# A change to a kernel

A Trainium2 kernel in raw Bass. Each change is traced through the code before it is run; then its result is given, and at the end why.

## The kernel

This version passes the check below. Parts that the changes do not touch are left out, as marked.

~~~python
from contextlib import ExitStack
import concourse.bass as bass
from concourse import mybir
ALU = mybir.AluOpType
ACT = mybir.ActivationFunctionType
F32 = mybir.dt.float32
BF16 = mybir.dt.bfloat16
I32 = mybir.dt.int32
U32 = mybir.dt.uint32
X = mybir.AxisListType.X
P = 128
MASKED_L0 = -1.0e22
MASKED_L1 = -1.0e30
EPS = 1e-5
LN_EXP_SET = "natural_log_exp_and_others"
EXP_SET = "exp_and_others"
NO_TOKEN = 1 << 20
def flamingo_gated_blocks(nc, a, out):
    B, S, D = a["x"].shape
    HEADS = 16
    HD = D // HEADS
    E0, F0, _ = a["L0_ffn_TW1"].shape
    FC = F0 // P
    RO = P // E0
    E1, _, F1X2 = a["L1_ffn_gate_up_proj"].shape
    F1 = F1X2 // 2
    C1 = F1 // P
    assert S == P and D == P and B == 8 and HD * HEADS == D
    SCALE = float(D) ** -0.5
    HG = 4
    HB = HD + 1
    VAL_STEP = P + HB
    UB = HEADS // HG
    UNITS = UB * B
    TILES = B * S // P + E1 - 1
    MAX_INNER = (TILES - 2) // 4
    MIN_INNER = 2
    LOADED = 4 * MAX_INNER + 5
    ROW = D + 1
    RECORD = ROW + D
    ctx = ExitStack()
    with ctx:
        def sb(name, shape, dt=F32):
            return ctx.enter_context(nc.sbuf_tensor(name, shape, dt))
        def ps(name, n=1):
            return ctx.enter_context(nc.psum_tensor(name, [P, 512 * n], F32))
        score_banks = [ps(f"bank{i}") for i in range(3)]
        pair_T = ps("pair_T", 2)
        bank = score_banks + [pair_T[:, 0:512], pair_T[:, 512:1024]] + [ps(f"bank{i}") for i in range(5, 8)]
        sorted_rows = nc.dram_tensor("sorted_rows", (LOADED * P, RECORD), F32, kind="Internal").ap()
        x = sb("x", [P, B, D])
        c = sb("c", [P, B, D])
        early = sb("early", [P, 35, P])
        mask_i = early[:, 0:8, :].bitcast(I32)
        pad_i = early[:, 8:16, :].bitcast(I32)
        w_raw = early[:, 16:35, :]
        mW2T = early[:, 0:32, :].rearrange("p (b c) (q r) -> p b c q r", b=B, r=RO)
        w_t = sb("w_t", [P, 19, P])
        WO, GW1, WK, WV, W1, W2, WQ, WG, WU, WD = 0, 1, 2, 3, 4, 8, 12, 13, 15, 17
        w_small = sb("w_small", [P, 2, P])
        gate2T = sb("gate2T", [P, E0])
        routerT = sb("routerT", [P, E1])
        b_out = sb("b_out", [P, D])
# ... lines 64 to 69 left out
        b_1 = sb("b_1", [P, FC])
        b_g2 = sb("b_g2", [E0, 1])
        tb1 = sb("tb1", [E0, F0])
        tb2 = sb("tb2", [E0 + 1, D])
        tw1 = sb("tw1", [P, F0 // RO, D])
        tw2 = sb("tw2", [P, D // RO, F0])
        gate_up = sb("gate_up", [P, E1, 2 * F1])
        down = sb("down", [P, E1, C1, D])
        ident = sb("ident", [P, P])
        ident_b = sb("ident_b", [P, P], BF16)
        before = sb("before", [P, P], BF16)
        ones_b = sb("ones_b", [P, P], BF16)
        head_of = sb("head_of", [P, HEADS])
        quad_of = sb("quad_of", [P, HG])
        same_row = sb("same_row", [P, RO])
        spread = sb("spread", [E0, P])
        eps = sb("eps", [P, 1])
        minus_half = sb("minus_half", [P, 1])
        empty_row = sb("empty_row", [P, RECORD])
        expert_no = sb("expert_no", [P, E1])
        expert_low = sb("expert_low", [P, E1])
# ... lines 91 to 117 left out
        h_sum = sb("h_sum", [P, B])
        gT = sb("gT", [E0, B])
        g_rows = sb("g_rows", [E0 + 1, B, P])
        g_col = sb("g_col", [P, B])
        g_mix = sb("g_mix", [P, B, RO])
        mb1 = sb("mb1", [P, FC, B])
        uT = tw1[:, :, :].rearrange("p (b c) t -> p b c t", b=B)
        q1T = [sb(f"q1T{i}", [P, P]) for i in range(2)]
        p1 = c
# ... lines 127 to 139 left out
        end_tile = sb("end_tile", [P, E1])
        tmp_te = sb("tmp_te", [P, LOADED, E1])
        tile_expert_f = sb("tile_expert_f", [P, LOADED])
        tile_expert = sb("tile_expert", [P, LOADED], I32)
        inner_i = sb("inner_i", [P, 1], I32)
        slot_i = sb("slot_i", [P, B], I32)
        x_rows = sb("x_rows", [P, B, RECORD])
        sharedT = tw1[:, 0:C1 * B, :].rearrange("p (c b) t -> p c b t", b=B)
        silu_sh = [tw1[:, 16 + 4 * i:20 + 4 * i, :].rearrange("p c t -> p (c t)") for i in range(4)]
        tail = tw2[:, :, :].rearrange("p q (c t) -> p (q c) t", t=P)
        xs_T = [tail[:, i, :] for i in range(2)]
        silu_g = [tail[:, 2 + 2 * i:4 + 2 * i, :].rearrange("p c t -> p (c t)") for i in range(2)]
        act_T = [tail[:, 6 + 2 * i:8 + 2 * i, :] for i in range(2)]
        y_out = [tail[:, 10 + i, :] for i in range(4)]
        w_tile = [tail[:, 14 + 4 * i:18 + 4 * i, :] for i in range(2)]
        sorted_in = early[:, :, :].rearrange("p c t -> p (c t)")[:, 0:LOADED * ROW].rearrange("p (t r) -> p t r", r=ROW)
        LOADS = [(0, 2), (2, 5), (5, LOADED)]
        acc_in = keys2
        ACC_LOADS = [(0, 2), (2, 6), (6, LOADED)]
        OUT_BANKS = (7, 2, 3, 6)
        SHARED = [(0, 0, 0, 1), (1, 0, 2, 3), (0, 1, 4, 5), (1, 1, 0, 1)]
        xs_in = [sb(f"xs_in{i}", [P, D]) for i in range(2)]
        token_of = [sb(f"token_of{i}", [P, 1], I32) for i in range(4)]
        names = """gates_loaded x_loaded0 x_loaded1 x_loaded2 c_loaded0 c_loaded1 c_loaded2 mask_loaded0 mask_loaded1 mask_turned0 mask_turned1 w_loaded small_loaded tw1_loaded tw2_loaded experts_loaded
            vector_step scalar_step pool_step
            ident_made consts_bf16 consts_made eps_made empty_made heads_made spread_made tanh_made
            bq_scaled wout_scaled x_plus_bout vh_scaled pad_copied pad_made mask_made
            var_ready rstd_ready rstd1_ready xn_written rows_T rows_T_out_v rows_T_out_s
            pre_ready pre_out_v pre_out_s keys_made vals_made
            scores max_made probs_made probs_T probs_T_out heads_out heads_T_out heads_back o_normed o_T o_T_out
            projected x1_made xn2_made xn2_T xn2_T_out gate_hidden gate_summed
            gate_out g_made g_spread g_mixed mb1_made g_rows_made mixed mixed_out hidden gelu_made ffn_out x2_made
            var3_ready rstd3_ready xn3_made xn3_T xn3_T_out q_ready q_out scores1 max1_made probs1 rden1_made probs1_T probs1_T_out
            attn1 x3_made var4_ready rstd4_ready xn4_made xn4_T xn4_T_out
            logits logit_max_made exp_made score_made one_hot_made ranks slots_made tiles_made rows_scaled rows_filled rows_sorted
            acc_loaded0 acc_loaded1 acc_loaded2
            shared_hidden shared_silu shared_act shared_out acc_made
            tiles_loaded0 tiles_loaded1 tiles_loaded2 tile_copied w_copied tile_T tile_T_out tile_gate tile_up tile_silu tile_act
            tile_y y_ready last_scattered fours_scattered scatter_begun y_scattered0 y_scattered1 y_scattered2 y_scattered3""".split()
        sem = {n: ctx.enter_context(nc.semaphore(n)) for n in names}
        y_scattered = [sem[f"y_scattered{i}"] for i in range(4)]
        block = ctx.enter_context(nc.Block())
        def as_row(v):
            return v.rearrange("(a d) -> a d", a=1)
        def as_col(v):
            return v.rearrange("(d a) -> d a", a=1)
        def vals_data(i):
            return vals[i][:, :].rearrange("p (g x) -> p g x", x=VAL_STEP)[:, :, 0:P].rearrange("p g (h e) -> p g h e", e=32)
        def vals_window(i, g, h):
            at = (g // 2) * 2 * VAL_STEP + (g % 2) * P + 32 * h
            return vals[i][:, at:at + 32]
        def heads_in(i):
            return bank[i][:, 0:2 * P].rearrange("p (k h e) -> p k h e", k=2, e=32)[:, :, :, 0:2 * HB].rearrange(
                "p k h (j e) -> p k j h e", e=HB)
        def in_bank(i, n=4):
            return bank[i][:, 0:n * P].rearrange("p (b t) -> p b t", t=P)
        PAIRS = UNITS // 2
        END = PAIRS + 5
        GROUPS = [(-1, "cT", 0, 3, "s"), (-1, "cT", 1, 4, "s"), (-1, "xn", 0, 1, "v"),
# ... lines 199 to 202 left out
                  (PAIRS + 3, "w", 4, 2, "s"), (PAIRS + 3, "w", 5, 0, "s")]
        PARTS = [(0, 1), (1, 4), (4, 8)]
        W_GROUPS = [(0, 2), (2, 4), (4, 8), (8, 12), (12, 16), (16, 19)]
        def group(what, j):
            return [g[1:3] for g in GROUPS].index((what, j))
        def pre_emptied(what, j):
            n = group(what, j)
            e = GROUPS[n][4]
            return sem["pre_out_" + e], sum(g[4] == e for g in GROUPS[:n + 1])
        def groups_at(s, engine=None):
            return [(n, *g[1:]) for n, g in enumerate(GROUPS) if g[0] == s and engine in (None, g[4])]
        def chain_row(p, offset):
            b, r = divmod(p - offset, 2)
            return b if r == 0 and 0 <= b < B else None
        HEADS_AT, BACK_AT, OUT_AT, GATE_AT = 3, 4, 5, 6
        def score_bank(u):
            return 6 if u == 3 else u % 3 if u < 3 else (u - 1) % 3
        STEPS = END
        @block.sync
        def _(sp):
            def load(dst, src, s, **kw):
                sp.dma_start(dst, src, **kw).then_inc(sem[s], 16)
            def load_x(i):
                rows = slice(*PARTS[i])
                load(x[:, rows, :], a["x"][rows].rearrange("b s d -> s b d"), f"x_loaded{i}")
            def load_mask(h):
                rows = slice(4 * h, 4 * h + 4)
                load(mask_i[:, rows, :], a["mask_Bx1xSxS2_ik1"][rows].rearrange("b o s k -> s (b o) k"),
                     f"mask_loaded{h}")
            load_x(0)
            load_mask(0)
            load_x(1)
            load_x(2)
            load_mask(1)
            for slot, name in ((WO, "L0_xattn_w_out"), (GW1, "L0_ffn_gate_w1"), (WK, "L1_xattn_Wk_w"),
                               (WV, "L1_xattn_Wv_w"), (WQ, "L1_xattn_Wq_w")):
                load(w_raw[:, slot, :], a[name], "w_loaded")
            for slot, name, n in ((W1, "L0_ffn_W1", FC), (WG, "L1_ffn_w_gate", C1), (WU, "L1_ffn_w_up", C1)):
                load(w_raw[:, slot:slot + n, :], a[name].rearrange("(c f) h -> f c h", c=n), "w_loaded")
            load(w_raw[:, W2:W2 + FC, :], a["L0_ffn_W2"].rearrange("h (c f) -> h c f", c=FC), "w_loaded")
            load(w_raw[:, WD:WD + C1, :], a["L1_ffn_w_down"].rearrange("h (c f) -> h c f", c=C1), "w_loaded")
            load(w_small[0:E0, 0, :], a["L0_ffn_gate_w2"], "w_loaded")
            load(w_small[0:E1, 1, :], a["L1_ffn_w_router"], "w_loaded")
            load(b_out[:], as_row(a["L0_xattn_b_out"]).partition_broadcast(P), "small_loaded")
            load(b_v[:], as_row(a["L1_xattn_Wv_b"]).partition_broadcast(P), "small_loaded")
            for dst, name in ((b_g1, "L0_ffn_gate_b1"), (b_q, "L1_xattn_Wq_b"), (b_k, "L1_xattn_Wk_b"),
                              (b_g2, "L0_ffn_gate_b2")):
                load(dst[:], as_col(a[name]), "small_loaded")
            load(b_1[:], a["L0_ffn_b1"].rearrange("(c f) -> f c", c=FC), "small_loaded", allow_slow_non_contiguous=True)
            load(tb1[:], a["L0_ffn_Tb1"], "small_loaded")
            load(tb2[0:E0, :], a["L0_ffn_Tb2"], "small_loaded")
            load(tb2[E0:E0 + 1, :], as_row(a["L0_ffn_b2"]), "small_loaded")
            load(pad_i, a["mask_BxS2_if1"].rearrange("(o b) k -> o b k", o=1).partition_broadcast(P), "small_loaded")
            sp.wait_ge(sem["mask_made"], 2)
            load(mask_next[32:P, 4:8, :], mask_b[0:P - 32, 4:8, :], "mask_turned1")
            load(mask_next[0:32, 4:8, :], mask_b[P - 32:P, 4:8, :], "mask_turned1")
            for e in range(E0):
                load(tw1[RO * e:RO * e + RO, :, :], a["L0_ffn_TW1"][e].rearrange("(q r) h -> r q h", r=RO), "tw1_loaded")
            for e in range(E0):
                load(tw2[RO * e:RO * e + RO, :, :], a["L0_ffn_TW2"][e].rearrange("(q r) f -> r q f", r=RO), "tw2_loaded")
            load(gate_up[:], a["L1_ffn_gate_up_proj"].rearrange("e h f -> h e f"), "experts_loaded")
            load(down[:], a["L1_ffn_down_proj"].rearrange("e (c f) h -> f e c h", c=C1), "experts_loaded")
            sp.wait_ge(sem["empty_made"], 3)
            load(sorted_rows.rearrange("(t p) r -> p t r", p=P),
                 empty_row[:, :].unsqueeze(1).to_broadcast([P, LOADED, RECORD]), "rows_filled")
            sp.wait_ge(sem["rows_sorted"], 16 * B)
            for i in range(len(LOADS)):
                lo, hi = LOADS[i]
                load(sorted_in[:, lo:hi, :], sorted_rows[lo * P:hi * P, 0:ROW].rearrange("(t p) r -> p t r", p=P),
                     f"tiles_loaded{i}")
                lo, hi = ACC_LOADS[i]
                load(acc_in[:, lo:hi, :], sorted_rows[lo * P:hi * P, ROW:RECORD].rearrange("(t p) d -> p t d", p=P),
                     f"acc_loaded{i}")
            sp.wait_ge(sem["tiles_made"], 1)
            inner = sp.value_load(inner_i[0:1, 0:1], min_val=MIN_INNER, max_val=MAX_INNER)
            for slot in y_scattered:
                sp.wait_ge(slot, 16 * inner + 16)
            sp.sem_inc(sem["fours_scattered"], 1)
            sp.wait_ge(sem["last_scattered"], 16)
        @block.gpsimd
        def _(pool):
            steps = [0]
            def step(i):
                steps[0] += 1
                i.then_inc(sem["pool_step"], 1)
                pool.wait_ge(sem["pool_step"], steps[0])
# ... lines 289 to 301 left out
            def make_vals(b):
                if b >= 2:
                    pool.wait_ge(sem["heads_out"], UB * (b - 1))
                pool.tensor_copy(vals_data(b % 2)[:, :, :, 0:HD], c[:, b, :].rearrange("p (g h d) -> p g h d", h=HG, d=HD)
                                 ).then_inc(sem["vals_made"], 1)
            def make_keys(b):
                pool.wait_ge(*pre_emptied("cT", 1 + b // 4))
                if b >= 2:
                    pool.wait_ge(sem["scores"], UB * (b - 1))
                pool.tensor_tensor(keys[b % 2], cT[:, b:b + 1, :].to_broadcast([P, HG, P]),
                                   quad_of[:, :].unsqueeze(2).to_broadcast([P, HG, P]), ALU.mult
                                   ).then_inc(sem["keys_made"], 1)
            def make_rstd(b):
                pool.wait_ge(sem["var_ready"], b + 4)
                step(pool.tensor_tensor(var_ln[:, b:b + 1], mv[:, 1, b, 1:2], eps[:], ALU.add))
                pool.tensor_tensor(rstd[:, 1, b:b + 1], var_ln[:, b:b + 1], minus_half[:], ALU.pow
                                   ).then_inc(sem["rstd1_ready"], 1)
            def first_rstd(i):
                lo, hi = PARTS[i]
                pool.wait_ge(sem["var_ready"], i + 1)
                step(pool.tensor_tensor(var_ln[:, lo:hi], mv[:, 0, lo:hi, 1], eps[:, :].to_broadcast([P, hi - lo]), ALU.add))
                pool.tensor_tensor(rstd[:, 0, lo:hi], var_ln[:, lo:hi], minus_half[:, :].to_broadcast([P, hi - lo]), ALU.pow
                                   ).then_inc(sem["rstd_ready"], 1)
            first_rstd(0)
            pool.wait_ge(sem["c_loaded0"], 16)
            make_vals(0)
            first_rstd(1)
            pool.wait_ge(sem["heads_made"], 1)
            make_keys(1)
            pool.wait_ge(sem["c_loaded1"], 16)
            make_vals(1)
            pool.wait_ge(sem["mask_loaded1"], 16)
            pool.wait_ge(sem["mask_made"], 1)
            pool.tensor_scalar(mask_b[:, 4:8, :], mask_i[:, 4:8, :], 0.0, MASKED_L0, ALU.is_equal, ALU.mult
# ... lines 336 to 338 left out
            pool.wait_ge(sem["tanh_made"], 1)
            pool.wait_ge(sem["small_loaded"], 11 * 16)
            step(pool.tensor_scalar(b_out[:], b_out[:], tgate[:, 0:1], None, ALU.mult))
            pool.tensor_scalar(b_q[:], b_q[:], SCALE, None, ALU.mult).then_inc(sem["bq_scaled"], 1)
            pool.wait_ge(sem["xn_written"], B)
            pool.tensor_tensor(x[:], x[:], b_out[:, :].unsqueeze(1).to_broadcast([P, B, D]), ALU.add
                               ).then_inc(sem["x_plus_bout"], 1)
            make_vals(2)
# ... lines 347 to 361 left out
            pool.iota(expert_low[:], [[1, E1]], base=-E1, channel_multiplier=0,
                      allow_small_or_imprecise_dtypes=True).then_inc(sem["consts_made"], 1)
            pool.iota(tile_no[:], [[1, LOADED]], base=0, channel_multiplier=0,
                      allow_small_or_imprecise_dtypes=True).then_inc(sem["consts_made"], 1)
            pool.tensor_scalar(pad_f[:], pad_i, 0.0, MASKED_L1, ALU.is_equal, ALU.mult).then_inc(sem["pad_copied"], 1)
# ... lines 367 to 370 left out
            make_rstd(1)
            pool.wait_ge(sem["c_loaded2"], 16)
            make_vals(4)
            pool.memset(empty_row[:, 0:D], 0.0).then_inc(sem["empty_made"], 1)
            pool.memset(empty_row[:, ROW:RECORD], 0.0).then_inc(sem["empty_made"], 1)
            pool.iota(empty_row[:, D:ROW].bitcast(I32), [[0, 1]], base=NO_TOKEN, channel_multiplier=0
                      ).then_inc(sem["empty_made"], 1)
            pool.iota(x_rows[:, :, D:ROW].bitcast(I32), [[P, B], [0, 1]], base=0, channel_multiplier=1
                      ).then_inc(sem["consts_made"], 1)
            for b in range(5, B):
                make_keys(b)
                make_rstd(b - 3)
                make_vals(b)
            for b in range(B - 3, B):
                make_rstd(b)
            pool.wait_ge(*pre_emptied("v", 1))
            pool.tensor_scalar(vh[:], vh[:], tgate[:, 1:2], None, ALU.mult).then_inc(sem["vh_scaled"], 1)
            pool.wait_ge(sem["g_made"], 1)
            pool.wait_ge(sem["consts_made"], 3)
            pool.tensor_copy(g_rows[0:E0, :, :], gT[:, :].unsqueeze(2).to_broadcast([E0, B, P])
                             ).then_inc(sem["g_rows_made"], 1)
            pool.wait_ge(sem["slots_made"], 1)
            pool.wait_ge(sem["rows_filled"], 16)
            for b in range(B):
                pool.wait_ge(sem["rows_scaled"], b + 1)
                pool.wait_ge(sem["acc_made"], b + 1)
                pool.indirect_dma_start(
                    out=sorted_rows, in_=x_rows[:, b, :], in_offset=None,
                    out_offset=bass.IndirectOffsetOnAxis(ap=slot_i[:, b:b + 1].bitcast(U32), axis=0)
                ).then_inc(sem["rows_sorted"], 16)
            pool.wait_ge(sem["tiles_made"], 1)
            inner = pool.value_load(inner_i[0:1, 0:1], min_val=MIN_INNER, max_val=MAX_INNER)
            def scatter_rows(k, t, done=None):
                pool.wait_ge(sem["y_ready"], 2 * t + 2)
                pool.sem_inc(sem["scatter_begun"], 1)
                pool.indirect_dma_start(
                    out=out.rearrange("b s d -> (b s) d"), in_=y_out[k], in_offset=None, bounds_check=B * S - 1,
                    oob_is_err=False,
                    out_offset=bass.IndirectOffsetOnAxis(ap=token_of[k][:, 0:1].bitcast(U32), axis=0)
                ).then_inc(done or y_scattered[k], 16)
            for k in range(4):
# ... lines 412 to 417 left out
        def _(act):
            A = nc.scalar.activation
            steps = [0]
            def step(i):
                steps[0] += 1
                i.then_inc(sem["scalar_step"], 1)
                act.wait_ge(sem["scalar_step"], steps[0])
            def inv_std(n, rows, done):
                step(A(var_ln[:, rows], mv[:, n, rows, 1], ACT.Ln, bias=eps[:, 0:1]))
                A(rstd[:, n, rows], var_ln[:, rows], ACT.Exp, scale=-0.5).then_inc(sem[done], 1)
            for i, (lo, hi) in enumerate(PARTS):
                act.dma_start(c[:, lo:hi, :], a["ctx_1024"][lo:hi].rearrange("b s d -> s b d")).then_inc(sem[f"c_loaded{i}"], 16)
            act.dma_start(gates[:, 0:2], as_row(a["g_xattn"]).partition_broadcast(P)).then_inc(sem["gates_loaded"], 16)
            act.dma_start(gates[:, 2:4], as_row(a["g_ffn"]).partition_broadcast(P)).then_inc(sem["gates_loaded"], 16)
            nc.scalar.preload_act_table_set(EXP_SET)
            def empty_groups(s):
                for n, what, j, at, e in groups_at(s, "s"):
                    act.wait_ge(sem["pre_ready"], n + 1)
                    if what == "k":
                        act.wait_ge(sem["small_loaded"], 11 * 16)
                        i = A(kT[:, 4 * j:4 * j + 4, :], in_bank(at), ACT.Identity, bias=b_k[:, 0:1])
                    elif what == "cT":
                        lo, hi = PARTS[j]
                        if j == 0:
                            act.wait_ge(sem["keys_made"], 1)
# ... lines 443 to 449 left out
            act.wait_ge(sem["mask_made"], 1)
            act.dma_start(mask_next[32:P, 0:4, :], mask_b[0:P - 32, 0:4, :]).then_inc(sem["mask_turned0"], 16)
            act.dma_start(mask_next[0:32, 0:4, :], mask_b[P - 32:P, 0:4, :]).then_inc(sem["mask_turned0"], 16)
            def exps(u):
                act.wait_ge(sem["max_made"], u + 1)
                if u >= 4:
                    act.wait_ge(sem["probs_T"], u - 3)
                for h in range(HG):
                    i = A(probs[u % 4][:, h, :], bank[score_bank(u)][:, h * P:(h + 1) * P], ACT.Exp, bias=neg_max[:, u, h:h + 1])
                i.then_inc(sem["probs_made"], 1)
            for p in range(STEPS):
# ... lines 461 to 484 left out
                if p == 0:
                    act.wait_ge(sem["gates_loaded"], 32)
                    A(tgate[:], gates[:], ACT.Tanh).then_inc(sem["tanh_made"], 1)
                empty_groups(p)
            act.wait_ge(sem["gate_out"], 1)
            A(gT[:], bank[2][0:E0, 0:B], ACT.Identity, scale=1.0 / S, bias=b_g2[:, 0:1]).then_inc(sem["g_made"], 1)
            nc.scalar.preload_act_table_set("gelu_apprx_tanh_and_others")
            act.wait_ge(sem["mb1_made"], 1)
# ... lines 493 to 499 left out
            for s in range(B + 6):
# ... lines 501 to 529 left out
                if 6 <= s:
                    b = s - 6
                    act.wait_ge(sem["xn4_T"], b + 1)
                    A(xnT[:, b, :], bank[7][:, 0:P], ACT.Copy).then_inc(sem["xn4_T_out"], 1)
            act.wait_ge(sem["logit_max_made"], 1)
            A(score[:], logit_max[:], ACT.Exp, scale=-1.0).then_inc(sem["exp_made"], 1)
            def shared_silu(i):
                act.wait_ge(sem["shared_hidden"], 2 * i + 1)
                A(silu_sh[i], bank[SHARED[i][2]][:], ACT.Silu).then_inc(sem["shared_silu"], 1)
            def scale_rows(lo, hi):
                for b in range(lo, hi):
                    A(x_rows[:, b, 0:D], xn[:, b, :], ACT.Copy, scale=score[:, b:b + 1]).then_inc(sem["rows_scaled"], 1)
            shared_silu(0)
            shared_silu(1)
            act.wait_ge(sem["score_made"], 1)
            scale_rows(0, 4)
            shared_silu(2)
            scale_rows(4, B)
            shared_silu(3)
            act.wait_ge(sem["tiles_made"], 1)
            inner = act.value_load(inner_i[0:1, 0:1], min_val=MIN_INNER, max_val=MAX_INNER)
            def tile_T_out(k, t):
                act.wait_ge(sem["tile_T"], t + 1)
                A(xs_T[k % 2], bank[k % 2][:, 0:P], ACT.Copy).then_inc(sem["tile_T_out"], 1)
            def w_copy(k, t, e):
                if t is not None:
                    act.wait_ge(sem["tile_up"], t - 1)
                A(w_tile[k % 2].rearrange("p c f -> p (c f)"),
                  gate_up[:, bass.ds(e, 1), :].rearrange("p a f -> p (a f)"), ACT.Copy).then_inc(sem["w_copied"], 1)
            def tile_silu(k, t):
                act.wait_ge(sem["tile_gate"], t + 1)
                A(silu_g[k % 2], bank[2 + k % 2][:, 0:F1], ACT.Silu).then_inc(sem["tile_silu"], 1)
            def experts_of(t, n):
                _, e = nc.values_load_multi_w_load_instructions(
                    tile_expert[0:1, bass.ds(t, n)], engines=(mybir.EngineType.Activation,), min_val=0, max_val=E1 - 1,
                    skip_runtime_bounds_check_because="a count, and clamped to the last expert where it is computed")
                return e
            def four(i, n=4):
                e = experts_of(4 * i + 3, n)
                for k in range(n):
                    t = 4 * i + k
                    w_copy(k + 3, t + 3, e[k])
                    tile_T_out(k + 3, t + 3)
                    tile_silu(k + 2, t + 2)
            act.wait_ge(sem["experts_loaded"], 32)
            e = experts_of(0, 3)
            w_copy(0, None, e[0])
            w_copy(1, None, e[1])
            tile_T_out(0, 0)
            tile_T_out(1, 1)
            tile_silu(0, 0)
            w_copy(2, 2, e[2])
            tile_T_out(2, 2)
            tile_silu(1, 1)
            four(0)
            with act.Fori(1, inner) as i:
                four(i)
            four(inner, 2)
            tile_silu(0, 4 * inner + 4)
        @block.vector
        def _(v):
            steps = [0]
            def step(i):
                steps[0] += 1
                i.then_inc(sem["vector_step"], 1)
                v.wait_ge(sem["vector_step"], steps[0])
            def row_stats(n, b):
                step(v.bn_stats(stats[:, b, :], x[:, b, :]))
                return v.bn_aggr(mv[:, n, b, :], stats[:, b, :])
            def normed(n, b, done):
                v.tensor_scalar(xn[:, b, :], x[:, b, :], mv[:, n, b, 0:1], rstd[:, n, b:b + 1],
                                ALU.subtract, ALU.mult).then_inc(sem[done], 1)
            v.wait_ge(sem["ident_made"], 1)
            step(v.tensor_reduce(head_of[:], ident[:, :].rearrange("p (h d) -> p h d", d=HD), X, ALU.add))
            v.tensor_reduce(quad_of[:], head_of[:, :].rearrange("p (g h) -> p h g", h=HG), X, ALU.add
                            ).then_inc(sem["heads_made"], 1)
            v.tensor_reduce(same_row[:], ident[:, :].rearrange("p (e r) -> p r e", r=RO), X, ALU.add
                            ).then_inc(sem["vector_step"], 1)
            step(v.tensor_copy(spread[:, :].rearrange("p (e r) -> p e r", r=RO),
                               ident[0:E0, 0:E0].unsqueeze(2).to_broadcast([E0, E0, RO])))
            steps[0] += 1
            v.wait_ge(sem["vector_step"], steps[0])
            def first_stats(j):
                v.wait_ge(sem[f"x_loaded{j}"], 16)
                for b in range(*PARTS[j]):
                    i = v.bn_stats(stats[:, b, :], x[:, b, :])
                step(i)
                for b in range(*PARTS[j]):
                    i = v.bn_aggr(mv[:, 0, b, :], stats[:, b, :])
                i.then_inc(sem["var_ready"], 1)
            def make_mask():
                v.wait_ge(sem["mask_loaded0"], 16)
                v.tensor_scalar(mask_b[:, 0:4, :], mask_i[:, 0:4, :], 0.0, MASKED_L0, ALU.is_equal, ALU.mult
                                ).then_inc(sem["mask_made"], 1)
            def first_normed(j):
                v.wait_ge(sem["rstd_ready"], j + 1)
                for b in range(*PARTS[j]):
                    normed(0, b, "xn_written")
            def empty_groups(s):
                for n, what, j, at, e in groups_at(s, "v"):
# ... lines 630 to 634 left out
                    elif what == "k":
                        v.wait_ge(sem["small_loaded"], 11 * 16)
                        i = v.tensor_scalar(kT[:, rows, :], in_bank(at), b_k[:, 0:1], None, ALU.add)
                    elif what == "v":
                        v.wait_ge(sem["small_loaded"], 11 * 16)
                        i = v.tensor_tensor(vh[:, rows, :], in_bank(at), b_v[:, :].unsqueeze(1).to_broadcast([P, 4, D]),
                                            ALU.add)
# ... lines 642 to 651 left out
            v.tensor_tensor(keys[0], bank[3][:, 0:P].unsqueeze(1).to_broadcast([P, HG, P]),
                            quad_of[:, :].unsqueeze(2).to_broadcast([P, HG, P]), ALU.mult).then_inc(sem["keys_made"], 1)
            first_normed(0)
            make_mask()
# ... lines 656 to 704 left out
            v.tensor_tensor(g_mix[:], g_col[:, :].unsqueeze(2).to_broadcast([P, B, RO]),
                            same_row[:, :].unsqueeze(1).to_broadcast([P, B, RO]), ALU.mult).then_inc(sem["g_mixed"], 1)
            v.wait_ge(sem["g_spread"], 2)
            v.tensor_tensor(mb1[:], bank[7][:, 0:FC * B].rearrange("p (c b) -> p c b", b=B),
                            b_1[:, :].unsqueeze(2).to_broadcast([P, FC, B]), ALU.add).then_inc(sem["mb1_made"], 1)
            w1_rows = w_t[:, W1:W1 + FC, :].rearrange("p c (q r) -> p (c q) r", r=RO)
            for m in range(16):
# ... lines 712 to 722 left out
            for s in range(B + 6):
# ... lines 724 to 753 left out
                if 4 <= s < B + 4:
                    b = s - 4
                    v.wait_ge(sem["x3_made"], b + 1)
                    row_stats(3, b).then_inc(sem["var4_ready"], 1)
            v.wait_ge(sem["logits"], 1)
            v.wait_ge(sem["consts_made"], 8)
            logits = bank[7][:, P:P + B * E1].rearrange("p (b e) -> p b e", e=E1)
            experts = expert_no[:, :].unsqueeze(1).to_broadcast([P, B, E1])
            v.tensor_reduce(logit_max[:], logits, X, ALU.max).then_inc(sem["logit_max_made"], 1)
            v.wait_ge(sem["logit_max_made"], 1)
            step(v.tensor_tensor(tmp_be[:], logits, logit_max[:, :].unsqueeze(2).to_broadcast([P, B, E1]), ALU.is_equal))
            step(v.scalar_tensor_tensor(out=tmp_be[:], in0=tmp_be[:], scalar=-float(E1), in1=experts, op0=ALU.mult, op1=ALU.add))
            step(v.tensor_reduce(choice[:], tmp_be[:], X, ALU.min))
            choices = choice[:, :].unsqueeze(2).to_broadcast([P, B, E1])
            numbers = expert_low[:, :].unsqueeze(1).to_broadcast([P, B, E1])
            v.tensor_tensor(one_hot_b[:], numbers, choices, ALU.is_equal).then_inc(sem["one_hot_made"], 1)
            v.tensor_tensor(one_hot[:], numbers, choices, ALU.is_equal).then_inc(sem["vector_step"], 1)
            steps[0] += 1
            v.wait_ge(sem["exp_made"], 1)
            step(v.tensor_scalar(score[:], score[:], 1.0, None, ALU.add))
            v.reciprocal(score[:], score[:]).then_inc(sem["score_made"], 1)
            def shared_act(i):
                f, h, gate_bank, up_bank = SHARED[i]
                v.wait_ge(sem["shared_hidden"], 2 * i + 2)
                v.wait_ge(sem["shared_silu"], i + 1)
                v.tensor_tensor(sharedT[:, f, 4 * h:4 * h + 4, :].rearrange("p b t -> p (b t)"),
                                bank[up_bank][:], silu_sh[i], ALU.mult).then_inc(sem["shared_act"], 1)
            def add_shared(b):
                v.wait_ge(sem["shared_out"], b + 1)
                v.scalar_tensor_tensor(out=x_rows[:, b, ROW:RECORD], in0=bank[OUT_BANKS[b % 4]][:, 0:P],
                                       scalar=tgate[:, 3:4], in1=x[:, b, :], op0=ALU.mult, op1=ALU.add
                                       ).then_inc(sem["acc_made"], 1)
            shared_act(0)
            v.wait_ge(sem["ranks"], 1)
            step(v.tensor_scalar(tiles_i[:], bank[6][:, 256:256 + E1], float(P - 1), None, ALU.add))
            step(v.tensor_scalar(tiles_i[:], tiles_i[:], 7, None, ALU.logical_shift_right))
# ... lines 790 to 796 left out
            with nc.allow_low_precision("whole numbers"):
                v.tensor_reduce(slot_i[:], tmp_be[:], X, ALU.add).then_inc(sem["slots_made"], 1)
            for b in range(4):
                add_shared(b)
# ... lines 801 to 809 left out
            step(v.tensor_scalar(inner_i[:], end_tile[:, E1 - 1:E1], -2.0, float(4 * MIN_INNER), ALU.add, ALU.max))
            v.tensor_scalar(inner_i[:], inner_i[:], 2, None, ALU.logical_shift_right).then_inc(sem["tiles_made"], 1)
            v.wait_ge(sem["tiles_made"], 1)
            inner = v.value_load(inner_i[0:1, 0:1], min_val=MIN_INNER, max_val=MAX_INNER)
            def tile_copy(k, t, first=False):
                if not first:
                    v.wait_ge(sem["tile_T"], t - 1)
                v.tensor_copy(xs_in[k % 2][:], sorted_in[:, bass.ds(t, 1), 0:D].rearrange("p a d -> p (a d)")
                              ).then_inc(sem["tile_copied"], 1)
            def tile_act(k, t):
                v.wait_ge(sem["tile_silu"], t + 1)
                v.wait_ge(sem["tile_up"], t + 1)
                v.tensor_tensor(act_T[k % 2].rearrange("p c t -> p (c t)"), bank[4 + k % 2][:, 0:F1], silu_g[k % 2],
                                ALU.mult).then_inc(sem["tile_act"], 1)
            def y_scaled(k, t, scattered):
                if scattered is not None:
                    v.wait_ge(y_scattered[k], scattered)
                v.tensor_copy(token_of[k][:], sorted_in[:, bass.ds(t, 1), D:ROW].rearrange("p a d -> p (a d)").bitcast(I32)).then_inc(sem["y_ready"], 1)
                v.wait_ge(sem["tile_y"], t + 1)
                v.scalar_tensor_tensor(out=y_out[k], in0=bank[6 + k % 2][:, 0:P], scalar=tgate[:, 3:4],
                                       in1=acc_in[:, bass.ds(t, 1), :].rearrange("p a d -> p (a d)"),
                                       op0=ALU.mult, op1=ALU.add).then_inc(sem["y_ready"], 1)
# ... lines 832 to 858 left out
        def _(pe):
            mm = pe.matmul
            def transpose(to, rows):
                n = rows.shape[0]
                return pe.transpose(to, rows, ident[0:n, 0:n])
            def col(i, n=1):
                return slice(i * P, (i + n) * P)
            BUSY = {("cT", 0): 6, ("cT", 1): 1, ("xn", 0): 3}
            def keep_busy(n):
                for _ in range(n):
                    mm(bank[2][:, 0:P], ident[:], ident[:], start=True, stop=True)
            def run_groups(s):
                for n, what, j, at, e in groups_at(s):
# ... lines 872 to 889 left out
                    elif what == "w":
                        pe.wait_ge(sem["w_loaded"], 12 * 16)
                        lo, hi = W_GROUPS[j]
                        for m in range(hi - lo):
# ... lines 894 to 909 left out
            def scores(p):
                b = p // 2
                if p == B:
                    pe.wait_ge(*pre_emptied("xn", 2))
                    pe.wait_ge(sem["mask_turned1"], 32)
                if p == 2:
                    pe.wait_ge(*pre_emptied("xn", 1))
                    pe.wait_ge(sem["mask_turned0"], 32)
                for u in (2 * p, 2 * p + 1):
                    if u >= 4:
# ... lines 920 to 934 left out
            def probs_transposed(q):
                if q == 0:
                    pe.wait_ge(*pre_emptied("cT", 1))
                else:
                    pe.wait_ge(sem["probs_T_out"], q)
                for u in (2 * q, 2 * q + 1):
                    pe.wait_ge(sem["probs_made"], u + 1)
                    for h in range(HG):
                        n = transpose(bank[3 + u % 2][:, col(h)], probs[u % 4][:, h, :])
                    n.then_inc(sem["probs_T"], 1)
# ... lines 945 to 991 left out
                    mm(bank[7][:, col(1)], oT[:], w_t[:, WO, :], start=True, stop=True).then_inc(sem["projected"], 1)
                b = chain_row(p, GATE_AT)
                if b is not None:
                    pe.wait_ge(sem["xn2_T_out"], b + 1)
                    mm(bank[7][:, col(1)], w_t[:, GW1, :], xnT[:, b, :], start=True, stop=True).then_inc(sem["gate_hidden"], 1)
                if 2 <= p < PAIRS + 2:
                    values(p - 2)
                run_groups(p)
            pe.wait_ge(*pre_emptied("w", 3))
            pe.wait_ge(sem["gate_summed"], B)
            mm(bank[2][0:E0, 0:B], gate2T[:], h_sum[:], start=True, stop=True).then_inc(sem["gate_out"], 1)
            pe.wait_ge(sem["g_made"], 1)
            mm(bank[2][:, 16:16 + B], spread[:], gT[:], start=True, stop=True).then_inc(sem["g_spread"], 1)
            for f in range(FC):
                n = mm(bank[7][:, f * B:(f + 1) * B], tb1[:, col(f)], gT[:], start=True, stop=True)
            n.then_inc(sem["g_spread"], 1)
            pe.wait_ge(*pre_emptied("w", 3))
            pe.wait_ge(sem["g_mixed"], 1)
            pe.wait_ge(sem["tw1_loaded"], 16 * E0)
            pe.wait_ge(sem["tw2_loaded"], 16 * E0)
            def mix(m):
                if m >= 4:
                    pe.wait_ge(sem["mixed_out"], m - 3)
                for j in range(4):
                    f, h = divmod(m - 8, 2)
                    w = tw1[:, 4 * m + j, :] if m < 8 else tw2[:, 4 * h + j, col(f)]
                    n = mm(bank[3 + m % 4][:, col(j)], w, g_mix[:], start=True, stop=True)
                n.then_inc(sem["mixed"], 1)
            for m in range(10):
                mix(m)
            pe.wait_ge(*pre_emptied("w", 5))
            pe.wait_ge(sem["mixed_out"], 8)
            for b in range(B):
                if b >= 2:
                    pe.wait_ge(sem["gelu_made"], b - 1)
                for f in range(FC):
                    n = mm(bank[b % 2][:, col(f)], mW1T[:, b, :, :].rearrange("p q r -> p (q r)")[:, col(f)],
                           xnT[:, b, :], start=True, stop=True)
# ... lines 1030 to 1036 left out
            def shared_part(w, h, at):
                mm(bank[at][:], w_t[:, w, :], xnT[:, 4 * h:4 * h + 4, :], start=True, stop=True
                   ).then_inc(sem["shared_hidden"], 1)
            for s in range(B + 8):
# ... lines 1041 to 1048 left out
                if 8 <= s:
# ... lines 1050 to 1052 left out
                    if b == B - 1:
                        n.then_inc(sem["logits"], 1)
                if 4 <= s < B + 4:
                    b = s - 4
# ... lines 1057 to 1092 left out
            def shared(i):
                f, h, gate_bank, up_bank = SHARED[i]
                for w, at in ((WG, gate_bank), (WU, up_bank)):
                    shared_part(w + f, h, at)
            pe.wait_ge(sem["q_out"], B)
            shared_part(WG + 1, 0, 2)
            pe.wait_ge(sem["one_hot_made"], 1)
            pe.wait_ge(sem["consts_bf16"], 3)
            mm(bank[6][:, P:P + B * E1], before[:], one_hot_b[:], start=True, stop=False, skip_group_check=True)
            for b in range(B - 1):
                mm(bank[6][:, P + (b + 1) * E1:P + B * E1], ones_b[:],
                   one_hot_b[:, b:b + 1, :].to_broadcast([P, B - 1 - b, E1]), start=False, stop=(b == B - 2),
                   skip_group_check=True)
            for b in range(B):
                n = mm(bank[6][:, 256:256 + E1], ones_b[:], one_hot_b[:, b, :], start=False, stop=(b == B - 1),
                       skip_group_check=True)
            n.then_inc(sem["ranks"], 1)
            def shared_down(h):
                for b in range(4 * h, 4 * h + 4):
                    if b == 3:
                        pe.wait_ge(sem["slots_made"], 1)
                    if b >= 4:
                        pe.wait_ge(sem["acc_made"], b - 3)
                    for f in range(C1):
                        n = mm(bank[OUT_BANKS[b % 4]][:, 0:P], sharedT[:, f, b, :], w_t[:, WD + f, :],
                               start=(f == 0), stop=(f == C1 - 1))
                    n.then_inc(sem["shared_out"], 1)
            shared_part(WU + 1, 0, 3)
            shared(2)
            pe.wait_ge(sem["shared_act"], 2)
            shared_down(0)
            shared(3)
            pe.wait_ge(sem["shared_act"], 4)
            shared_down(1)
            for _ in range(9):
                mm(bank[0][:], ident[:], w_t[:, WG:WG + 4, :], start=True, stop=True)
            pe.wait_ge(sem["experts_loaded"], 32)
            pe.wait_ge(sem["acc_made"], B)
            pe.wait_ge(sem["tiles_made"], 1)
            inner = pe.value_load(inner_i[0:1, 0:1], min_val=MIN_INNER, max_val=MAX_INNER)
            def experts_of(t, n):
                _, e = nc.values_load_multi_w_load_instructions(
                    tile_expert[0:1, bass.ds(t, n)], engines=(mybir.EngineType.PE,), min_val=0, max_val=E1 - 1,
                    skip_runtime_bounds_check_because="a count, and clamped to the last expert where it is computed")
                return e
            def tile_transpose(k, t):
                pe.wait_ge(sem["tile_copied"], t + 1)
                transpose(bank[k % 2][:, 0:P], xs_in[k % 2][:]).then_inc(sem["tile_T"], 1)
            def tile_hidden(k, t):
                pe.wait_ge(sem["tile_T_out"], t + 1)
                pe.wait_ge(sem["w_copied"], t + 1)
                for at, half, done in ((2, 0, "tile_gate"), (4, C1, "tile_up")):
                    for f in range(C1):
                        n = mm(bank[at + k % 2][:, col(f)], w_tile[k % 2][:, half + f, :], xs_T[k % 2], start=True, stop=True)
                    n.then_inc(sem[done], 1)
            def tile_down(k, t, e, first=False):
                pe.wait_ge(sem["tile_act"], t + 1)
                if not first:
                    pe.wait_ge(sem["y_ready"], 2 * t)
                for f in range(C1):
                    n = mm(bank[6 + k % 2][:, 0:P], act_T[k % 2][:, f, :],
                           down[:, bass.ds(e, 1), f, :].rearrange("p a h -> p (a h)"), start=(f == 0), stop=(f == C1 - 1))
                n.then_inc(sem["tile_y"], 1)
            tile_transpose(0, 0)
# ... lines 1157 to 1160 left out
            def four(i, first=False, last=False):
                e = experts_of(4 * i, 5 if last else 4)
                for k in range(4):
                    t = 4 * i + k
                    tile_down(k, t, e[k], first and k == 0)
                    if not last or k < 2:
                        tile_transpose(k + 3, t + 3)
                    if not last or k < 3:
                        tile_hidden(k + 2, t + 2)
                if last:
                    tile_down(0, t + 1, e[4])
# ... lines 1172 to 1175 left out
_INS = ['x', 'ctx_1024', 'mask_Bx1xSxS2_ik1', 'mask_BxS2_if1', 'g_xattn', 'g_ffn', 'L0_xattn_w_out', 'L0_xattn_b_out',
        'L0_ffn_gate_w1', 'L0_ffn_gate_b1', 'L0_ffn_gate_w2', 'L0_ffn_gate_b2', 'L0_ffn_W1', 'L0_ffn_b1', 'L0_ffn_W2',
        'L0_ffn_b2', 'L0_ffn_TW1', 'L0_ffn_Tb1', 'L0_ffn_TW2', 'L0_ffn_Tb2', 'L1_xattn_Wq_w', 'L1_xattn_Wq_b',
        'L1_xattn_Wk_w', 'L1_xattn_Wk_b', 'L1_xattn_Wv_w', 'L1_xattn_Wv_b', 'L1_ffn_w_router', 'L1_ffn_gate_up_proj',
        'L1_ffn_down_proj', 'L1_ffn_w_gate', 'L1_ffn_w_up', 'L1_ffn_w_down']
def kernel(**inputs):
# ... lines 1182 to 1187 left out
    for name in _INS:
        arr = _np.ascontiguousarray(inputs[name])
        arrays[f"in_{name}"] = arr
        args[name] = nc.dram_tensor(f"in_{name}", arr.shape, _mybir.dt.from_np(arr.dtype), kind="ExternalInput").ap()
    out = nc.dram_tensor("out_x", inputs["x"].shape, _mybir.dt.float32, kind="ExternalOutput").ap()
# ... lines 1193 to 1196 left out
~~~

## The check

Each version is built for the chip and then run in the instruction-level simulator with its race detector on. The run must end, and the outputs must be finite and agree with the reference within bounds. A version can fail by a data race, a semaphore race, a deadlock, NaN or inf, wrong values, a read of memory that it has not written, or a refusal by the build. The simulator fills memory that was never written with NaN and refuses most reads of bytes that still belong to an earlier tile. The race detector takes semaphore waits and drains, with what follows from them, as order. Queue order serves between TensorE's matmuls and transposes, except in the row-tile case below; on another engine it does not order a compute instruction's write after an earlier compute instruction's read, whatever the distance. It also counts as data races, when nothing orders them, two engines on one PSUM bank and 32-partition quadrant, reads included; two matmuls from different row tiles of one tiling mode into one bank and quadrant; and two Pool instructions in which different Q7 cores both read or both write the same 16 partitions, the cores being counted from each operand's start partition. A wait on an engine's compute instruction covers its earlier compute instructions. Most reads of SBUF or PSUM bytes last written under another tensor's name are refused, padding included.

## Change 1, to the kernel above

~~~diff
--- before.py
+++ after.py
@@ -36,6 +36,9 @@
     MAX_INNER = (TILES - 2) // 4
     MIN_INNER = 2
     LOADED = 4 * MAX_INNER + 5
+    FILLS = (LOADED + 3) // 4
+    TURNS = 3
+    EXPERTS_IN = 2 * E0 + E1 // 2 + E1 // 4
     ROW = D + 1
     RECORD = ROW + D
     ctx = ExitStack()
@@ -160,7 +163,7 @@
         SHARED = [(0, 0, 0, 1), (1, 0, 2, 3), (0, 1, 4, 5), (1, 1, 0, 1)]
         xs_in = [sb(f"xs_in{i}", [P, D]) for i in range(2)]
         token_of = [sb(f"token_of{i}", [P, 1], I32) for i in range(4)]
-        names = """gates_loaded x_loaded0 x_loaded1 x_loaded2 c_loaded0 c_loaded1 c_loaded2 mask_loaded0 mask_loaded1 mask_turned0 mask_turned1 w_loaded small_loaded tw1_loaded tw2_loaded experts_loaded
+        names = """gates_loaded x_loaded0 x_loaded1 x_loaded2 c_loaded0 c_loaded1 c_loaded2 mask_loaded0 mask_loaded1 mask_turned0 mask_turned1 w_loaded small_loaded in_turn0 in_turn1 in_turn2
             vector_step scalar_step pool_step
             ident_made consts_bf16 consts_made eps_made empty_made heads_made spread_made tanh_made
             bq_scaled wout_scaled x_plus_bout vh_scaled pad_copied pad_made mask_made
@@ -171,7 +174,7 @@
             gate_out g_made g_spread g_mixed mb1_made g_rows_made mixed mixed_out hidden gelu_made ffn_out x2_made
             var3_ready rstd3_ready xn3_made xn3_T xn3_T_out q_ready q_out scores1 max1_made probs1 rden1_made probs1_T probs1_T_out
             attn1 x3_made var4_ready rstd4_ready xn4_made xn4_T xn4_T_out
-            logits logit_max_made exp_made score_made one_hot_made ranks slots_made tiles_made rows_scaled rows_filled rows_sorted
+            logits logit_max_made exp_made score_made one_hot_made ranks slots_made tiles_made rows_scaled rows_sorted
             acc_loaded0 acc_loaded1 acc_loaded2
             shared_hidden shared_silu shared_act shared_out acc_made
             tiles_loaded0 tiles_loaded1 tiles_loaded2 tile_copied w_copied tile_T tile_T_out tile_gate tile_up tile_silu tile_act
@@ -218,6 +221,9 @@
         def score_bank(u):
             return 6 if u == 3 else u % 3 if u < 3 else (u - 1) % 3
         STEPS = END
+        def wait_in_turn(engine, n):
+            for turn in range(TURNS):
+                engine.wait_ge(sem[f"in_turn{turn}"], 16 * ((n - turn + TURNS - 1) // TURNS))
         @block.sync
         def _(sp):
             def load(dst, src, s, **kw):
@@ -256,15 +262,26 @@
             sp.wait_ge(sem["mask_made"], 2)
             load(mask_next[32:P, 4:8, :], mask_b[0:P - 32, 4:8, :], "mask_turned1")
             load(mask_next[0:32, 4:8, :], mask_b[P - 32:P, 4:8, :], "mask_turned1")
+            begun = [0]
+            def load_in_turn(dst, src):
+                turn, n = begun[0] % TURNS, begun[0] // TURNS
+                if n:
+                    sp.wait_ge(sem[f"in_turn{turn}"], 16 * n)
+                load(dst, src, f"in_turn{turn}")
+                begun[0] += 1
             for e in range(E0):
-                load(tw1[RO * e:RO * e + RO, :, :], a["L0_ffn_TW1"][e].rearrange("(q r) h -> r q h", r=RO), "tw1_loaded")
+                load_in_turn(tw1[RO * e:RO * e + RO, :, :], a["L0_ffn_TW1"][e].rearrange("(q r) h -> r q h", r=RO))
             for e in range(E0):
-                load(tw2[RO * e:RO * e + RO, :, :], a["L0_ffn_TW2"][e].rearrange("(q r) f -> r q f", r=RO), "tw2_loaded")
-            load(gate_up[:], a["L1_ffn_gate_up_proj"].rearrange("e h f -> h e f"), "experts_loaded")
-            load(down[:], a["L1_ffn_down_proj"].rearrange("e (c f) h -> f e c h", c=C1), "experts_loaded")
+                load_in_turn(tw2[RO * e:RO * e + RO, :, :], a["L0_ffn_TW2"][e].rearrange("(q r) f -> r q f", r=RO))
+            for e in range(0, E1, 2):
+                load_in_turn(gate_up[:, e:e + 2, :], a["L1_ffn_gate_up_proj"][e:e + 2].rearrange("e h f -> h e f"))
+            for e in range(0, E1, 4):
+                load_in_turn(down[:, e:e + 4, :, :], a["L1_ffn_down_proj"][e:e + 4].rearrange("e (c f) h -> f e c h", c=C1))
             sp.wait_ge(sem["empty_made"], 3)
-            load(sorted_rows.rearrange("(t p) r -> p t r", p=P),
-                 empty_row[:, :].unsqueeze(1).to_broadcast([P, LOADED, RECORD]), "rows_filled")
+            for n in range(FILLS):
+                lo, hi = 4 * n, min(4 * n + 4, LOADED)
+                load_in_turn(sorted_rows[lo * P:hi * P, :].rearrange("(t p) r -> p t r", p=P),
+                             empty_row[:, :].unsqueeze(1).to_broadcast([P, hi - lo, RECORD]))
             sp.wait_ge(sem["rows_sorted"], 16 * B)
             for i in range(len(LOADS)):
                 lo, hi = LOADS[i]
@@ -390,7 +407,7 @@
             pool.tensor_copy(g_rows[0:E0, :, :], gT[:, :].unsqueeze(2).to_broadcast([E0, B, P])
                              ).then_inc(sem["g_rows_made"], 1)
             pool.wait_ge(sem["slots_made"], 1)
-            pool.wait_ge(sem["rows_filled"], 16)
+            wait_in_turn(pool, EXPERTS_IN + FILLS)
             for b in range(B):
                 pool.wait_ge(sem["rows_scaled"], b + 1)
                 pool.wait_ge(sem["acc_made"], b + 1)
@@ -571,7 +588,7 @@
                     w_copy(k + 3, t + 3, e[k])
                     tile_T_out(k + 3, t + 3)
                     tile_silu(k + 2, t + 2)
-            act.wait_ge(sem["experts_loaded"], 32)
+            wait_in_turn(act, EXPERTS_IN)
             e = experts_of(0, 3)
             w_copy(0, None, e[0])
             w_copy(1, None, e[1])
@@ -1007,8 +1024,7 @@
             n.then_inc(sem["g_spread"], 1)
             pe.wait_ge(*pre_emptied("w", 3))
             pe.wait_ge(sem["g_mixed"], 1)
-            pe.wait_ge(sem["tw1_loaded"], 16 * E0)
-            pe.wait_ge(sem["tw2_loaded"], 16 * E0)
+            wait_in_turn(pe, 2 * E0)
             def mix(m):
                 if m >= 4:
                     pe.wait_ge(sem["mixed_out"], m - 3)
@@ -1126,7 +1142,7 @@
             shared_down(1)
             for _ in range(9):
                 mm(bank[0][:], ident[:], w_t[:, WG:WG + 4, :], start=True, stop=True)
-            pe.wait_ge(sem["experts_loaded"], 32)
+            wait_in_turn(pe, EXPERTS_IN)
             pe.wait_ge(sem["acc_made"], B)
             pe.wait_ge(sem["tiles_made"], 1)
             inner = pe.value_load(inner_i[0:1, 0:1], min_val=MIN_INNER, max_val=MAX_INNER)
~~~

### Trace

1. The hunks in order.
 - Constants: `FILLS`, `TURNS = 3` and `EXPERTS_IN` are added.
 - `names`: `tw1_loaded`, `tw2_loaded`, `experts_loaded` and `rows_filled` go, and `in_turn0..2` come.
 - `wait_in_turn(engine, n)` is added beside `score_bank`.
 - Sync engine: loads of `tw1`, `tw2`, `gate_up`, `down` and the fill of `sorted_rows` go through `load_in_turn`. `gate_up` is cut by two experts, `down` by four, and the fill by four tiles.
 - Pool: the wait before the scatter into `sorted_rows` becomes `wait_in_turn(pool, EXPERTS_IN + FILLS)`.
 - Activation: the wait before `experts_of(0, 3)` becomes `wait_in_turn(act, EXPERTS_IN)`.
 - TensorE: two waits before `mix` become `wait_in_turn(pe, 2 * E0)`, and the later expert wait becomes `wait_in_turn(pe, EXPERTS_IN)`.
 No buffer, bank or compute operand changes.

2. Sizes. W1 occupies slots 4 to 8, so FC = 4 and F0 = 512. `uT` views `tw1[:, :, :]` as `(b c)` with b = 8, and `mix` uses `tw1[:, 4 * m + j, :]` for m < 8, so F0 // RO = 32, RO = 16 and E0 = 8. WG takes two slots, so C1 = 2. E1 is not printed. `bank[6][:, P:P + B * E1]` must end by column 256, where the counts start, so E1 is at most 16. Take E1 = 16: TILES = 23, MAX_INNER = 5, LOADED = 25. `sorted_in` needs 25 * 129 = 3225 of 4480 columns, which agrees. With E1 = 8, LOADED = 17.

3. Are the constants equal to the loads issued? The loops issue 8 for `tw1`, 8 for `tw2`, 16 / 2 = 8 for `gate_up` and 16 / 4 = 4 for `down`: 28. `EXPERTS_IN` = 16 + 8 + 4 = 28. With E1 = 8 the loops give 16 + 4 + 2 = 22 and the constant gives 22. `FILLS` = 28 // 4 = 7 for LOADED = 25, and the loop runs `range(FILLS)`. The counts agree wherever E1 is a multiple of four.

4. Does `wait_in_turn` divide the counts as the loads do? Load number i goes to turn i % 3.
 - n = 16: turn 0 carries loads 0, 3, 6, 9, 12, 15, that is 6. The formula gives (16 + 2) // 3 = 6, then 17 // 3 = 5 and 16 // 3 = 5. The sum is 16, and values 96, 80, 80 are waited for.
 - n = 28: 30 // 3 = 10, 29 // 3 = 9, 28 // 3 = 9. The sum is 28.
 - n = 35: 37 // 3 = 12, 36 // 3 = 12, 35 // 3 = 11. The sum is 35.
 Each value is reached exactly by the last load wanted on its turn, and none exceeds what is ever posted.

5. Can a wait be met by increments from another load in flight on the same semaphore? The Trainium skill's DMA page warns that two DMAs in flight on one semaphore can satisfy a count before the earlier has landed, because each engine posts its own +1. Here `if n: sp.wait_ge(sem[f"in_turn{turn}"], 16 * n)` runs before each further load of the turn. First trips: loads 0, 1, 2 have n = 0 and issue at once on three separate semaphores. Load 3 waits turn 0 for 16, then issues. Load 15 waits turn 0 for 80. Load 18, the first to pass TensorE's 96 on turn 0, waits for 96 itself. Load 34, the last, has turn 1 and n = 11 and waits for 176. At most one load is open per semaphore, so 16 * k means the k-th load has landed. A TensorE wait for 96 that runs late finds a larger value, and `wait_ge` still passes; nothing clears the semaphores.

6. Can the sync engine now stall in a cycle? Its new waits are only on DMAs it has already issued, and those wait for nobody. The other wait in the stretch, `sp.wait_ge(sem["empty_made"], 3)`, is in its old place after the expert loads. Pool posts `empty_made` before it reaches its `in_turn` wait, and TensorE's first `in_turn` wait comes after the gate, once the attention loop is done. Everything other engines need earlier from the sync queue (`x`, masks, weights, `small_loaded`, `mask_turned1`) is issued before load 0. The first 28 loads therefore complete with no help from TensorE or Activation. The fills then need only the Pool memsets and iota. No cycle appears among the printed waits.

7. Are the readers of the loaded buffers still covered? `mix` reads `tw1` and `tw2` on TensorE after loads 0 to 15. `tw1` later becomes `uT` and `sharedT`, and `tw2` becomes `tail`. Since all sixteen writes are covered by TensorE's wait before the first `mix` matmul, whatever follows from `mixed` and later matmuls follows the loads too. Activation's `w_copy` reads `gate_up` after 28 loads, as does TensorE's `tile_down` on `down`. Each engine waits itself, as before. `values`, `four` and other bodies are partly left out, so whether another line names a removed semaphore cannot be seen; every printed use has been replaced.

8. Is `sorted_rows` filled wholly before the scatter? Fills cover tiles 0 to 4, 4 to 8, up to 20 to 24, then `min(28, 25)` gives 24 to 25. All 25 * 128 rows are written with no overlap, and the single-tile fill has shape [128, 1, 257] on both sides. Pool waits for 35 loads, including the last three fills (32, 33, 34 on turns 2, 0, 1), before its first `indirect_dma_start`. The sync engine reads back after `rows_sorted` reaches 128, which follows all eight scatters. Hence filler, scatter and reload stay ordered.

9. Are the new slices legal? `gate_up[:, e:e + 2, :]` is [128, 2, 512], matching `[e:e + 2]` turned to `h e f`. `down[:, e:e + 4, :, :]` is [128, 4, 2, 128], matching `f e c h`. The partition dimension is dim 0 on the SBUF side and the last dimension is contiguous. Each is a narrower form of the old operand. Descriptor counts fall, far from 65,535 per engine. Semaphores go from four names to three, and the largest value is 192.

10. Weighing. The riskiest new access is the Pool scatter over rows just filled, closed by `wait_in_turn(pool, EXPERTS_IN + FILLS)` together with the per-turn `sp.wait_ge`, which makes each count unambiguous. Counts, slices and order all close, and timing only moves later. The remaining doubt is a left-out line that uses a removed name, or an E1 not divisible by four. The forecast is a pass.

Verdict before the run: it passes the check (chance of passing: 91 in 100).

### Result

The version passed the check. It also gave the right result on a Trainium2 chip.

## Why change 1 passed

A near version failed with a semaphore race:

~~~text
SemaphoreRace: SP (I-87) waits for semaphore $113 tw1_loaded >= 16, which can be met by SP (I-83) (incremented it to 16) and also by SP (I-85) (incremented it to 48): on hardware the wait may pass after either.
~~~

From that version to this one (the hunks that bear on the fault; 6 others are left out):

~~~diff
--- before.py
+++ after.py
@@ -220,4 +222,7 @@
             return 6 if u == 3 else u % 3 if u < 3 else (u - 1) % 3
         STEPS = END
+        def wait_in_turn(engine, n):
+            for turn in range(TURNS):
+                engine.wait_ge(sem[f"in_turn{turn}"], 16 * ((n - turn + TURNS - 1) // TURNS))
         @block.sync
         def _(sp):
@@ -258,26 +263,24 @@
             load(mask_next[32:P, 4:8, :], mask_b[0:P - 32, 4:8, :], "mask_turned1")
             load(mask_next[0:32, 4:8, :], mask_b[P - 32:P, 4:8, :], "mask_turned1")
-            def in_flight(s, begun, most=3):
-                if begun >= most:
-                    sp.wait_ge(sem[s], 16 * (begun - most + 1))
+            begun = [0]
+            def load_in_turn(dst, src):
+                turn, n = begun[0] % TURNS, begun[0] // TURNS
+                if n:
+                    sp.wait_ge(sem[f"in_turn{turn}"], 16 * n)
+                load(dst, src, f"in_turn{turn}")
+                begun[0] += 1
             for e in range(E0):
-                in_flight("tw1_loaded", e)
-                load(tw1[RO * e:RO * e + RO, :, :], a["L0_ffn_TW1"][e].rearrange("(q r) h -> r q h", r=RO), "tw1_loaded")
+                load_in_turn(tw1[RO * e:RO * e + RO, :, :], a["L0_ffn_TW1"][e].rearrange("(q r) h -> r q h", r=RO))
             for e in range(E0):
-                in_flight("tw2_loaded", e)
-                load(tw2[RO * e:RO * e + RO, :, :], a["L0_ffn_TW2"][e].rearrange("(q r) f -> r q f", r=RO), "tw2_loaded")
-            for e in range(E1):
-                in_flight("experts_loaded", e)
-                load(gate_up[:, e, :], a["L1_ffn_gate_up_proj"][e], "experts_loaded")
+                load_in_turn(tw2[RO * e:RO * e + RO, :, :], a["L0_ffn_TW2"][e].rearrange("(q r) f -> r q f", r=RO))
             for e in range(0, E1, 2):
-                in_flight("experts_loaded", E1 + e // 2)
-                load(down[:, e:e + 2, :, :], a["L1_ffn_down_proj"][e:e + 2].rearrange("e (c f) h -> f e c h", c=C1),
-                     "experts_loaded")
+                load_in_turn(gate_up[:, e:e + 2, :], a["L1_ffn_gate_up_proj"][e:e + 2].rearrange("e h f -> h e f"))
+            for e in range(0, E1, 4):
+                load_in_turn(down[:, e:e + 4, :, :], a["L1_ffn_down_proj"][e:e + 4].rearrange("e (c f) h -> f e c h", c=C1))
             sp.wait_ge(sem["empty_made"], 3)
             for n in range(FILLS):
-                in_flight("rows_filled", n)
                 lo, hi = 4 * n, min(4 * n + 4, LOADED)
-                load(sorted_rows[lo * P:hi * P, :].rearrange("(t p) r -> p t r", p=P),
-                     empty_row[:, :].unsqueeze(1).to_broadcast([P, hi - lo, RECORD]), "rows_filled")
+                load_in_turn(sorted_rows[lo * P:hi * P, :].rearrange("(t p) r -> p t r", p=P),
+                             empty_row[:, :].unsqueeze(1).to_broadcast([P, hi - lo, RECORD]))
             sp.wait_ge(sem["rows_sorted"], 16 * B)
             for i in range(len(LOADS)):
@@ -1022,6 +1025,5 @@
             pe.wait_ge(*pre_emptied("w", 3))
             pe.wait_ge(sem["g_mixed"], 1)
-            pe.wait_ge(sem["tw1_loaded"], 16 * E0)
-            pe.wait_ge(sem["tw2_loaded"], 16 * E0)
+            wait_in_turn(pe, 2 * E0)
             def mix(m):
                 if m >= 4:
~~~

The easiest place to break was the throttle in `load_in_turn`, which waits for a partial count of DMAs on the sync queue. It holds because load i uses `in_turn{i % 3}`, and `sp.wait_ge(sem[f"in_turn{turn}"], 16 * n)` precedes every later load on that semaphore. At most one load is open per semaphore, so 16·n can only mean its first n loads have landed.

The near version kept three loads open on one semaphore. At the fourth `tw1` load, `in_flight` waited for 16·(3 − 3 + 1) = 16 with three loads issued. The message names that wait (I-87) and says I-83 (to 16) or I-85 (to 48) can meet it. The Trainium skill's DMA page gives the ground: engines finish independently, so increments of later DMAs can fill an earlier count.

The kernel before the change also put many loads on `tw1_loaded`, but its only printed wait was for the total, `16 * E0`, which needs every load.

The consumers' counts also fit: `wait_in_turn` with 16 asks 96, 80, 80, the sum of all sixteen loads. In the near version the partial wait only limited issue, and its printed consumers (`tw1_loaded`, `tw2_loaded`) waited for full totals; harm from it on a chip was not run.

The trace in hindsight. Step 5 decided it: one open load per semaphore, with load 18 waiting for 96 and load 34 for 176, both right on recount. Steps 3 and 4 also recount (28 loads; 12, 12, 11 for 35).

Step 6 is false in "complete with no help from TensorE or Activation". Load 0 follows `sp.wait_ge(sem["mask_made"], 2)`; Pool's mask write follows `make_keys(1)`, which waits on `pre_emptied("cT", 1)`, a group that Activation empties after `pre_ready`. The next sentence, that the fills need only the Pool memsets and iota, misses that these come after `make_vals(4)` in Pool's queue, which waits on `heads_out`. No cycle results, since TensorE's first printed `in_turn` wait comes much later.

The increment beside Pool's mask write is left out. E1 = 16 was a guess. The pass settles the doubt about leftover uses of removed semaphore names.

To carry over. When a DMA queue is throttled by a wait for part of a semaphore's count, check that every load on that semaphore which the wait does not count makes its increments after the wait or after the increments that the wait counts; then check that the consumers' per-semaphore counts add up to all the loads they need.
